# A change to a kernel

A Trainium2 kernel in raw Bass. Each change is traced through the code before it is run; then its result is given, and at the end why.

## The inputs

The reference program's inputs, by name, type and shape:

~~~text
x: float32 [8, 128, 512]
ctx_4096: float32 [8, 128, 512]
fside_Bx32xSxS2_0: float32 [8, 32, 128, 128]
mask_BxSxS2_bk0: bool [8, 128, 128]
L0_attn_up_w: float32 [128, 512]
L0_attn_gate_w: float32 [128, 512]
L0_attn_local_point: float32 [128]
L0_attn_local_approx_output: float32 [512, 128]
L0_attn_fuse_weight: float32 [512, 128, 6]
L0_attn_discount_factor: float32 [6]
L0_attn_ffn_gate_w: float32 [1248, 512]
L0_attn_ffn_up_w: float32 [1248, 512]
L0_attn_ffn_down_w: float32 [512, 1248]
L0_xattn_Wq: float32 [512, 4096]
L0_xattn_Wk: float32 [512, 4096]
L0_xattn_Wv: float32 [512, 4096]
L0_xattn_Wo: float32 [4096, 512]
L0_ffn_W_org: float32 [512, 512]
L0_ffn_lora_down: float32 [8, 512, 64]
L0_ffn_lora_up: float32 [8, 64, 512]
L0_ffn_lora_keys: float32 [8, 128]
L0_ffn_Wq: float32 [128, 512]
L1_attn_qkv_w: float32 [12288, 512]
L1_attn_out_w: float32 [512, 4096]
L1_attn_gate_w: float32 [4096, 512]
L1_attn_norm_w: float32 [4096]
L1_xattn_Wq: float32 [512, 512]
L1_xattn_Wk: float32 [512, 128]
L1_xattn_Wv: float32 [512, 128]
L1_xattn_Wo: float32 [512, 512]
L1_ffn_weight_q3: int8 [8192, 12]
L1_ffn_weight_norm: float32 [8192, 1]
L1_ffn_bias: float32 [512]
~~~

## The kernel

This version passes the check below. Parts that the changes do not touch are left out, as marked.

~~~python
import numpy as np
import concourse.bass as bass
from concourse import mybir
from contextlib import ExitStack
FP32 = mybir.dt.float32
F32R = mybir.dt.float32r
I32 = mybir.dt.int32
U8 = mybir.dt.uint8
ACT = mybir.ActivationFunctionType
ALU = mybir.AluOpType
AX = mybir.AxisListType
P = 128
B, S, D = 8, 128, 512
T = B * S
KC = D // P
HALF = T // 2
HB = B // 2
NSLOT, PIECE = 5, 1024
TAYLOR = 7
FG = 5
FPAD = FG * 256
HG = 16
E, R = 8, 64
KVH, GQ, HD = 8, 4, 16
EPS = 1e-5
MASKED = 1e30
PJ_PER = dict(ln=B, taylor=4, ffn=FG * 8, l0x=HG * 16, l0f=8, l1a=HG * 20, l1xv=4, l1x=4 * KC, l1f=4)
PJ_ORDER = ["ln0", "taylor", "ffn", "ln1", "l0x", "ln2", "l0f", "ln3", "l1a", "ln4", "l1xv", "l1x", "l1f", "ln5"]
OU_PER = dict(taylor=B, ffn=FG * B, l0x=HG * B, l0f=2 * B, l1a=HG * B, l1x=B, l1f=B)
OU_ORDER = ["taylor", "ffn", "l0x", "l0f", "l1a", "l1x", "l1f"]
CONSTS_IN = ["identity", "local_point", "discount", "bias", "lora_keys", "lora_wq", "expert_rows", "norm_w",
             "one", "block_mask", "q3", "q3_norm"]
FFN_STEPS = [("F", 0), ("F", 1), ("O", 0), ("F", 2), ("O", 1), ("F", 3), ("O", 2), ("O", 3)]
# ... lines 34 to 38 left out
def halves(engine, groups, half):
    last = groups - 1
    half((0, 0), None)
    with engine.Fori(0, last) as i:
        half((i, 1), (i, 0))
        half((i + 1, 0), (i, 1))
    half((last, 1), (last, 0))
    half(None, (last, 1))
def pairs(engine, pair):
    pair(0, True, False)
    with engine.Fori(1, B // 2 - 1) as i:
        pair(i, False, False)
    pair(B // 2 - 1, False, True)
def starts(order, per):
    at, out = 0, {}
    for name in order:
        out[name] = at
        at += per["ln" if name[:2] == "ln" else name]
    return out
PJ = starts(PJ_ORDER, PJ_PER)
HI = starts(PJ_ORDER, {k: v if k in ("ln", "l1x", "l1f") else 2 if k == "l1xv" else 0 for k, v in PJ_PER.items()})
OU = starts(OU_ORDER, OU_PER)
SC = dict(l0x=0, l1a=HG * B, l1x=2 * HG * B)
PV = dict(l0x=0, l1a=HG * B, l1x=2 * HG * B)
TP = dict(l0x=0, l1x=HG * B)
SLOT = dict(
    taylor=[0] * 5,
# ... lines 66 to 70 left out
    l1x=[3 + FG + 2 * HG, 2 + FG + 2 * HG, 2 + FG + 2 * HG, 2 + 2 * HG, 2 + HG],
    l1x_o=[3 + FG + 2 * HG, 3 + 2 * HG],
)
def build(nc, a):
    ctx = ExitStack()
    with ctx:
        def sb(name, shape, dt=FP32):
            return ctx.enter_context(nc.sbuf_tensor(name, shape, dt))
        def psum(name):
            return ctx.enter_context(nc.psum_tensor(name, [P, 512], FP32))
        def sem(name):
            return ctx.enter_context(nc.semaphore(name))
        RAW = sb("raw", [P, NSLOT, PIECE])
        WH = sb("w_hi", [P, NSLOT, PIECE], F32R)
        WL = sb("w_lo", [P, NSLOT, PIECE], F32R)
        X = sb("x", [P, B, D])
        XTH = sb("xt_hi", [P, KC, T], F32R)
        XTL = sb("xt_lo", [P, KC, T], F32R)
        with ExitStack() as shared:
            Y = shared.enter_context(nc.sbuf_tensor("y", [P, B, D], FP32))
            SQ = shared.enter_context(nc.sbuf_tensor("sumsq", [P, B, 256], FP32))
            G = shared.enter_context(nc.sbuf_tensor("gate", [P, 2, 512], FP32))
            F = shared.enter_context(nc.sbuf_tensor("silu", [P, 2, 512], FP32))
        CH = sb("ctx_hi", [P, KC, T], F32R)
        CL = sb("ctx_lo", [P, KC, T], F32R)
        NA = 3840
        with ExitStack() as shared:
            QK = shared.enter_context(nc.sbuf_tensor("queries_keys", [P, 4, 512], FP32))
            VT = shared.enter_context(nc.sbuf_tensor("values", [P, HB, 256], FP32))
            TA = shared.enter_context(nc.sbuf_tensor("probs_turned", [P, 2, 256], FP32))
        AH = sb("act_hi", [P, NA], F32R)
        AL = sb("act_lo", [P, NA], F32R)
        with ExitStack() as shared:
            FS = shared.enter_context(nc.sbuf_tensor("side", [P, 2, HB, 2, S], FP32))
        KXH = sb("keys_hi", [P, 2, 512], F32R)
        KXL = sb("keys_lo", [P, 2, 512], F32R)
        with ExitStack() as shared:
            M = shared.enter_context(nc.sbuf_tensor("mask_bias", [P, B, S], FP32))
            MI = shared.enter_context(nc.sbuf_tensor("mask_int", [P, B, S // 4], I32))
            QI = shared.enter_context(nc.sbuf_tensor("q3_int", [P, 4, 64, 3], I32))
        VP = sb("values_padded", [P, 2, PIECE], F32R)
        PR = sb("probs", [P, 2, 512])
        DT = sb("decay", [P, 256])
        IDN = sb("identity", [P, P])
        BIAS = sb("bias", [P, D])
        Q3 = sb("q3_packed", [P, 4, 16 * 3], I32)
        QN = sb("q3_norm", [P, 4, 16])
        QT = sb("q3_tmp", [P, 4, 64], I32)
        QU = sb("q3_tmp2", [P, 4, 64], I32)
        QN2 = sb("q3_norm2", [P, 64])
        ST = sb("bn_stats", [P, B, 6])
        MV = sb("bn_mean_var", [P, B, 2])
        VE = sb("var_eps", [P, B])
        SD = sb("std", [P, B])
        RS = sb("rstd", [P, B])
        LP = sb("local_point", [P, 1])
        DC = sb("discount", [P, 6])
        CE = sb("coef_exp", [P, 6])
        MX = sb("row_max", [P, 4, 4])
        NM = sb("neg_max", [P, 4, 4])
        SU = sb("row_sum", [P, 4, 2])
        SM = sb("row_sum_min", [P, 2])
        RC = sb("row_recip", [P, 8])
        KEYS = sb("lora_keys", [P, E])
        LQ = sb("lora_wq", [P, KC, P])
        SEL = sb("expert_rows", [E, KC, P])
        XM = sb("x_sum", [P, KC, B])
        XM2 = sb("x_sum_lo", [P, KC, B])
        XM3 = sb("x_sum_all", [P, KC, B])
        LQT = sb("lora_q", [P, B])
        LS = sb("lora_exp", [B, E])
        LSM = sb("lora_stats", [B, 4])
        LCO = sb("lora_coef", [B, E])
        LCT = sb("lora_coef_t", [E, B])
        LCR = sb("lora_coef_rows", [P, KC, B])
        NW = sb("norm_w", [P, 2 * HG])
        ONE = sb("one", [P, 1])
        BM = sb("block_mask", [P, GQ])
        SS = sb("mean_sq", [P, B])
        SSD = sb("mean_sq_std", [P, B])
        YR = sb("y_scale", [P, B])
        pj = [psum("pj0"), psum("pj1")]
        sc = [psum("sc0"), psum("sc1")]
        tp = psum("tp")
# ... lines 155 to 167 left out
        pj_full, pj_hi, pj_done = sem("pj_full"), sem("pj_hi"), sem("pj_done")
        ou_full, x_done = sem("ou_full"), sem("x_done")
        sc_full, sc_done = sem("sc_full"), sem("sc_done")
        tp_full, pt_hi, tp_done = sem("tp_full"), sem("pt_hi"), sem("tp_done")
        pv_full, ct_hi, pv_done = sem("pv_full"), sem("ct_hi"), sem("pv_done")
# ... lines 173 to 182 left out
        pads_zero, pad_ready, on_done, lx_pn = (sem(n) for n in ("pads_zero", "pad_ready", "on_done", "lx_pn"))
        kr_full, kr_hi, kr_lo, kx_ready, lx_max, lx_nm, lx_exp, lx_rc, lx_on = (sem(n) for n in
            ("kr_full", "kr_hi", "kr_lo", "kx_ready", "lx_max", "lx_nm", "lx_exp", "lx_rc", "lx_on"))
        dq, w_deq, bias_added = sem("dq"), sem("w_deq"), sem("bias_added")
        def f32(ap):
            return ap.bitcast(FP32)
        def wslot(t, s, cols):
            return t[:, s, :].rearrange("p (c n) -> p c n", n=cols)
        def wpair(t, s, cols):
            return t[:, s:s + 2, :].rearrange("p s (c n) -> p (s c) n", n=cols)
        def heads_of(which, h, j):
            return QK[:, 2 * which + h, j * S:(j + 1) * S]
        def tile_b(t):
            return t[:, 3584:3840]
        def grp(t, m):
            return t[:, m * 512:(m + 1) * 512]
        def q1(t, c):
            return t[:, c * 256:(c + 1) * 256]
        V1 = 1024
        PT1 = V1 + B * P
        ON1 = PT1 + 1024
        SUMS = SU[:, :, :].rearrange("p a b -> p (a b)")
        PADS = [(WH[:, 4, :], WL[:, 4, :]), (VP[:, 0, :], VP[:, 1, :])]
        FSF = FS[:, :, :, :, :].rearrange("p a b h s -> p (a b h s)")
        TY = [FSF[:, n * 512:(n + 1) * 512] for n in range(4)]
        MF = M[:, :, :].rearrange("p b s -> p (b s)")
        GT = [FSF[:, 0:256], FSF[:, 256:512]]
        SQT = [FSF[:, 512:768], FSF[:, 768:1024]]
        HF = [MF[:, 0:512], MF[:, 512:1024]]
        SG = PR[:, 0, :]
        def part(t, j):
            return t[:, j // 2, (j % 2) * 256:(j % 2 + 1) * 256]
        def score(j):
            return sc[j // 2][:, (j % 2) * 256:(j % 2 + 1) * 256]
        def turned_probs(j):
            return tp[:, (j % 2) * 256:(j % 2 + 1) * 256]
        def nth(base, i, per, j):
            return i * per + (base + j), (base + j) % 2
# ... lines 221 to 223 left out
        CONSTS = [IDN[:], LP[:], DC[:], BIAS[:], KEYS[:], LQ[:], SEL[:], NW[:], ONE[:], BM[:], Q3[:], QN[:]]
        @block.sync
        def _(sp):
            def load(s, k, src):
                if not isinstance(k, int) or k > 0:
                    sp.wait_ge(w_ready[s], k)
                sp.dma_start(RAW[:, s, :], src).then_inc(w_in[s], 16)
            def load_ctx(n, c):
                if n or c >= 2:
                    sp.wait_ge(c_ready, KC * n + max(c - 1, 0))
                sp.dma_start(FSF[:, (c % 2) * T:(c % 2 + 1) * T], a["ctx_t"][c]).then_inc(c_in[c % 2], 16)
# ... lines 235 to 253 left out
            with sp.Fori(0, HG) as i:
                for s in range(4):
                    load(s, i + SLOT["l0x"][s], a["l0x_w"][bass.ds(i, 1), s].rearrange("a p n -> (a p) n"))
                for hf in range(2):
                    sp.wait_ge(sx_nm, i * B + (hf + 1) * HB)
                    sp.dma_start(FS[:, hf].rearrange("p b h s -> p (b h s)"),
                                 a["side"][bass.ds(i, 1), hf].rearrange("a p n -> (a p) n")).then_inc(fs_in[hf], 16)
            for s in range(NSLOT):
                load(s, SLOT["l0f"][s], a["l0f_w"][s])
# ... lines 263 to 281 left out
        def _(pool):
            def hold(*waits):
                for s, v in waits:
                    pool.wait_ge(s, v)
                pool.sem_inc(passed, 1)
            def split_lo(s, k):
                pool.wait_ge(w_hi[s], k + 1)
                pool.tensor_tensor(WL[:, s, :], RAW[:, s, :], f32(WH[:, s, :]), ALU.subtract).then_inc(w_ready[s], 1)
            def split(s, k, free=None):
                pool.wait_ge(w_in[s], k * 16 + 16)
                hold(*([free] if free else []))
                pool.tensor_tensor(WH[:, s, :], RAW[:, s, :], ONE[:].broadcast_to((P, PIECE)), ALU.mult).then_inc(w_hi[s], 1)
                pool.wait_ge(w_hi[s], k + 1)
                pool.tensor_tensor(WL[:, s, :], RAW[:, s, :], f32(WH[:, s, :]), ALU.subtract).then_inc(w_ready[s], 1)
            def split_ctx(n):
                for c in range(KC):
                    src = FSF[:, (c % 2) * T:(c % 2 + 1) * T]
                    pool.wait_ge(c_in[c % 2], 16 * (2 * n + c // 2 + 1))
                    pool.tensor_tensor(CH[:, c, :], src, ONE[:].broadcast_to((P, T)), ALU.mult).then_inc(c_hi, 1)
                    pool.wait_ge(c_hi, KC * n + c + 1)
                    pool.tensor_tensor(CL[:, c, :], src, f32(CH[:, c, :]), ALU.subtract).then_inc(c_ready, 1)
            pool.wait_ge(consts_in, 16 * len(CONSTS))
            for s in range(NSLOT):
# ... lines 305 to 313 left out
            def add_masks(i):
                for hf in range(2):
                    pool.wait_ge(fs_in[hf], i * 16 + 16)
                    for h in range(2):
                        pool.tensor_tensor(FS[:, hf, :, h, :], FS[:, hf, :, h, :], M[:, hf * HB:(hf + 1) * HB, :],
                                           ALU.add).then_inc(fm_ready[hf], 1)
# ... lines 320 to 340 left out
                    split_lo(s, i + SLOT["l1a"][s])
            for s in (0, 1, 3, 2, 4):
                split_lo(s, SLOT["l1x"][s])
            pool.wait_ge(la_y, B)
            split_ctx(1)
            pool.wait_ge(pj_full, PJ["l1xv"] + 4)
            for pads in PADS:
                pool.wait_ge(w_deq, 1)
                for t in pads:
                    pool.memset(f32(t), 0.0).then_inc(pads_zero, 1)
            pool.wait_ge(pads_zero, 4)
            pool.wait_ge(pj_done, PJ["l1xv"] + 4)
            pool.wait_ge(kr_lo, 2 * KC)
            def pair(i, first, last):
                def pad_values(bb):
                    hold((pv_full, i * 16 + (PV["l1x"] + 8 * bb - 8)))
                    for t, pad in zip((AH, AL), PADS[bb % 2]):
                        src = f32(t[:, bass.ds(i * 256 + (V1 + bb * P), P)]).rearrange("p (k w) -> p k w", w=HD)
                        pool.tensor_tensor(pad.rearrange("p (k w) -> p k w", w=P)[:, :, 0:HD], src,
                                           ONE[:].unsqueeze(2).broadcast_to((P, KVH, HD)), ALU.mult).then_inc(pad_ready, 1)
                def block_keys(n, part):
                    t, kx = ((CH, KXH), (CL, KXL))[part]
                    if part == 0:
                        hold((sc_full, i * 16 + (SC["l1x"] + 2 * n - 2)))
                    keys = f32(t[:, n % KC, bass.ds(i * 256 + n // KC * S, S)])
                    pool.tensor_tensor(kx[:, n % 2, :].rearrange("p (j s) -> p j s", j=GQ),
                                       keys.unsqueeze(1).broadcast_to((P, GQ, S)),
                                       BM[:].unsqueeze(2).broadcast_to((P, GQ, S)), ALU.mult).then_inc(kx_ready, 1)
                if first:
                    for n in range(2):
                        block_keys(n, 0)
                        block_keys(n, 1)
                    pad_values(0)
                for m in range(16):
                    hold((lx_rc, i * 16 + (m + 1)))
                    p = PR[:, m % 2, :].rearrange("p (h s) -> p h s", h=GQ)
                    pool.tensor_tensor(p, p, RC[:, m % 2 * GQ:(m % 2 + 1) * GQ].unsqueeze(2).broadcast_to((P, GQ, S)),
                                       ALU.mult).then_inc(lx_pn, 1)
                    if not (last and m >= 12):
                        block_keys(m // 2 + 2, m % 2)
                    if m == 6:
                        pad_values(1)
                    if m == 14 and not last:
                        pad_values(2)
            pairs(pool, pair)
        @block.tensor
        def _(pe):
            def mm3(out, w, x, first=True, last=True):
                (wh, wl), (xh, xl) = w, x
                pe.matmul(out, wh, xh, start=first, stop=False)
                pe.matmul(out, wh, xl, start=False, stop=False)
                return pe.matmul(out, wl, xh, start=False, stop=last)
            def pj_free(n):
                if not isinstance(n, int) or n >= 2:
                    pe.wait_ge(pj_done, n - 1)
            def ou_free(n):
                if not isinstance(n, int) or n >= 2:
                    pe.wait_ge(x_done, n - 1)
            def layer_norm(l):
                for b in range(B):
                    n = PJ[f"ln{l}"] + b
                    pe.wait_ge(ln_x, B * l + b + 1)
                    pj_free(n)
                    for c in range(KC):
                        last = pe.transpose(pj[n % 2][:, c * P:(c + 1) * P], PR[:, b % 2, c * P:(c + 1) * P], IDN[:])
                    last.then_inc(pj_full, 1)
            def project(fill, w, x, width=512):
                n, bank = fill
                pj_free(n)
                for c in range(KC):
                    last = mm3(pj[bank][:, 0:width], w(c), x(c), c == 0, c == KC - 1)
                last.then_inc(pj_full, 1)
            def both(ts, f):
                return tuple(f(t) for t in ts)
            XT, C, W, A = (XTH, XTL), (CH, CL), (WH, WL), (AH, AL)
            def wide(x, hf):
                return lambda c: both(x, lambda t: t[:, c, hf * HALF:(hf + 1) * HALF])
            def rows(x, b):
                return lambda c: both(x, lambda t: t[:, c, b * S:(b + 1) * S])
            def wcols(s, j, cols=256, width=P):
                return lambda c: both(W, lambda t: wslot(t, s, cols)[:, c, j * width:(j + 1) * width])
            def wrows(s):
                return lambda c: both(W, lambda t: wpair(t, s, 512)[:, c, :])
            def ready(s, k):
                pe.wait_ge(w_ready[s], k + 1)
# ... lines 426 to 622 left out
            for hf in range(2):
                if hf:
                    for f in range(2):
                        n, bank = nth(PJ["l1xv"], 0, 0, 2 + f)
                        pj_free(n)
                        for b in range(HB):
                            last = pe.transpose(pj[bank][:, b * S:(b + 1) * S], TY[f][:, b * S:(b + 1) * S], IDN[:])
                        last.then_inc(pj_full, 1)
                for m, bank in enumerate(key_banks[hf]):
                    if hf and m >= 2:
# ... lines 633 to 639 left out
            def pair(i, first, last):
                def queries(f):
                    w = lambda c: both(W, lambda t: wpair(t, 0, 512)[:, c, f % KC * P:(f % KC + 1) * P])
                    x = lambda c: both(XT, lambda t: t[:, c, bass.ds(i * 256 + f // KC * 256, 256)])
                    project(nth(PJ["l1x"], i, KC, f), w, x, 256)
                def scores(m):
                    bb, c, u = m // 8 % 2, m // 2 % 4, m % 2
                    n, bank = nth(SC["l1x"], i, 16, m)
                    if m % 16 in (0, 2, 4, 6):
                        pe.wait_ge(pj_done, i * KC + (PJ["l1x"] + m // 16 * KC + c + 1))
                    if u == 0:
                        pe.wait_ge(kx_ready, i * 16 + (2 * (m // 2) + 2))
                    pe.wait_ge(lx_exp, i * 16 + (m + 1))
                    r = slice(64 * u, 64 * u + 64)
                    mm3(sc[bank][:], both(A, lambda t: q1(t, c)[r, bb * S:(bb + 1) * S]),
                        both((KXH, KXL), lambda t: t[r, (m // 2) % 2, :])).then_inc(sc_full, 1)
                def transposes(m):
                    n, bank = nth(TP["l1x"], i, 16, m)
                    pe.wait_ge(lx_pn, i * 16 + (m + 1))
                    pe.wait_ge(tp_done, n + 2)
                    for h in range(GQ):
                        done = pe.transpose(tp[:, h * S:(h + 1) * S], PR[:, bank, h * S:(h + 1) * S], IDN[:])
                    done.then_inc(tp_full, 1)
                def values(m):
                    bb, k = m // 8, m % 8
                    out = (pv, ou[1])[bb % 2]
                    n, bank = nth(TP["l1x"], i, 16, m)
                    if k == 0:
                        pe.wait_ge(pad_ready, i * 4 + (2 * bb + 2))
                        if not (first and bb == 0):
                            pe.wait_ge(on_done, i * 2 + bb)
                    pe.wait_ge(tp_done, n + 3)
                    mm3(out[:], tuple(t[:, 112 * k:112 * k + P] for t in PADS[bb % 2]),
                        both(A, lambda t: t[:, PT1 + bank * 512:PT1 + (bank + 1) * 512]),
                        k == 0, k == 7).then_inc(pv_full, 1)
                def output(bb):
                    pe.wait_ge(on_done, i * 2 + (2 + bb))
                    pe.wait_ge(x_done, i * 2 + (OU["l1x"] + bb))
                    for c in range(KC):
                        done = mm3(ou[0][:], both(A, lambda t: t[:, ON1 + c * P:ON1 + (c + 1) * P]),
                                   wrows(2)(c), c == 0, c == KC - 1)
                    done.then_inc(ou_full, 1)
# ... lines 682 to 703 left out
            pairs(pe, pair)
            pe.wait_ge(w_deq, 1)
            for c in range(KC):
                n, bank = nth(PJ["l1f"], 0, 0, c)
                pj_free(n)
                for o in range(KC):
                    last = pe.transpose(pj[bank][:, o * P:(o + 1) * P], RAW[:, 0:2, :].rearrange("p s (o i) -> p (s o) i", i=512)[:, o, c * P:(c + 1) * P], IDN[:])
                last.then_inc(pj_full, 1)
            layer_norm(5)
            for b in range(B):
# ... lines 714 to 720 left out
        def _(act):
            def hi(fill, dst, src, scale=1.0):
                act.wait_ge(pj_full, fill[0] + 1)
                act.activation(dst, src, ACT.Copy, scale=scale).then_inc(pj_hi, 1)
            def layer_norm(l):
                act.wait_ge(ln_var, l + 1)
                act.activation(SD[:], VE[:], ACT.Sqrt).then_inc(ln_std, 1)
                for b in range(B):
                    n, bank = nth(PJ[f"ln{l}"], 0, 0, b)
                    hi((n, bank), XTH[:, :, b * S:(b + 1) * S], pj[bank][:].rearrange("p (c s) -> p c s", c=KC))
            def weight_hi(s, k):
                act.wait_ge(w_in[s], k * 16 + 16)
                act.wait_ge(w_hi[s], k)
                act.activation(WH[:, s, :], RAW[:, s, :], ACT.Copy).then_inc(w_hi[s], 1)
# ... lines 735 to 763 left out
            def l0x_half(now, before):
                for kind, n in L0X_STEPS:
# ... lines 766 to 772 left out
                    def exps(j):
                        act.wait_ge(sx_nm, i * B + (hf * HB + j + 9))
                        for h in range(2):
                            p = part(PR, j)[:, h * S:(h + 1) * S]
                            last = act.activation(p, p, ACT.Exp, bias=NM[:, j, h:h + 1], accum_out=SU[:, j, h:h + 1])
                        last.then_inc(sx_exp, 1)
# ... lines 779 to 800 left out
                    else:
                        act.wait_ge(pv_full, t + 1)
                        act.wait_ge(ou_full, t + OU["l0x"])
                        act.activation(tile_b(AH), pv[:, 0:256], ACT.Copy).then_inc(ct_hi, 1)
            halves(act, HG, l0x_half)
            layer_norm(2)
# ... lines 807 to 809 left out
            for hf in range(2):
                if hf:
                    act.wait_ge(ou_full, OU["l0f"] + B + HB)
                for e in range(KC):
                    n, bank = nth(PJ["l0f"], 0, 0, hf * 4 + e)
                    act.wait_ge(pj_done, n + 1)
                    act.activation(grp(AH, e), TY[bank], ACT.Copy).then_inc(lf_hi, 1)
            layer_norm(3)
            act.wait_ge(y_zero, 2)
            act.wait_ge(pv_done, PV["l1a"] + 1)
            def l1a_half(now, before):
                for kind, n in L1A_STEPS:
# ... lines 822 to 832 left out
                    elif kind == "F":
                        m, bank = nth(PJ["l1a"], i, 20, hf * 10 + n)
                        act.wait_ge(pj_full, m + 1)
                        if n in (4, 5):
                            if not isinstance(i, int) or i or hf:
                                act.wait_ge(la_gt, i * B + hf * HB)
                            act.activation(G[:, n - 4, :], pj[bank][:], ACT.Sigmoid).then_inc(la_sg, 1)
                        else:
                            x = n if n < 4 else n - 2
                            w = 512 if n < 4 else 256
                            act.activation(F[:, x % 2, 0:w], pj[bank][:, 0:w], ACT.Sigmoid).then_inc(la_sg, 1)
                        if hf and n in (1, 3, 5, 9):
                            slot = {1: 0, 3: 1, 5: 3, 9: 2}[n]
                            weight_hi(slot, i + (SLOT["l1a"][slot] + 1))
                    elif kind == "V":
                        bank = n % 2
                        act.wait_ge(la_gt, t + 1)
                        act.wait_ge(ou_full, t + OU["l1a"])
                        act.activation(tile_b(AH), GT[bank], ACT.Copy).then_inc(la_gfhi, 1)
                        act.wait_ge(la_sqa, t + 1)
                        act.activation(SQT[bank], pv[:, 0:256], ACT.Square).then_inc(pv_done, 1)
            halves(act, HG, l1a_half)
            act.wait_ge(la_v, 1)
            act.activation(SSD[:], SS[:], ACT.Sqrt).then_inc(la_a, 1)
            layer_norm(4)
            for hf in range(2):
                if hf:
                    for f in range(2):
                        fill = nth(PJ["l1xv"], 0, 0, 2 + f)
                        hi(fill, AH[:, V1 + f * HALF:V1 + (f + 1) * HALF], pj[fill[1]][:])
                act.wait_ge(kr_full, hf + 1)
                for m, bank in enumerate(key_banks[hf]):
                    act.activation(CH[:, m, hf * HALF:(hf + 1) * HALF], bank[:], ACT.Copy).then_inc(kr_hi, 1)
            for s in range(2, 4):
                act.wait_ge(w_in[s], (SLOT["l1x_o"][s - 2] + 1) * 16)
                act.activation(WH[:, s, :], RAW[:, s, :], ACT.Copy).then_inc(w_hi[s], 1)
            def pair(i, first, last):
                def queries(f):
                    fill = nth(PJ["l1x"], i, KC, f)
                    hi(fill, q1(AH, f % KC), pj[fill[1]][:, 0:256])
                def exps(m):
                    n, bank = nth(0, i, 16, m)
                    act.wait_ge(lx_nm, n + 1)
                    for h in range(GQ):
                        at = bank * GQ + h
                        done = act.activation(PR[:, bank, h * S:(h + 1) * S], sc[bank][:, h * S:(h + 1) * S], ACT.Exp,
                                              bias=NM[:, bank, h:h + 1], scale=HD ** -0.5,
                                              accum_out=SUMS[:, at:at + 1])
                    done.then_inc(lx_exp, 1)
                def heads(bb):
                    act.wait_ge(pv_full, i * 16 + (PV["l1x"] + 8 * bb + 8))
                    act.wait_ge(ou_full, i * 2 + (OU["l1x"] + bb))
                    act.activation(AH[:, ON1:ON1 + 512], (pv, ou[1])[bb % 2][:], ACT.Copy).then_inc(lx_on, 1)
                if first:
                    for c in range(KC):
                        queries(c)
                    exps(0)
                for m in range(16):
                    n, bank = nth(TP["l1x"], i, 16, m)
                    if not (last and m == 15):
                        exps(m + 1)
                    if m == 0 and not first:
                        queries(3)
                    if m in (10, 12, 14) and not last:
                        queries(KC + (m - 10) // 2)
                    act.wait_ge(tp_full, n + 1)
                    act.wait_ge(pv_full, i * 16 + (PV["l1x"] + m - 1))
                    act.activation(AH[:, PT1 + bank * 512:PT1 + (bank + 1) * 512], tp[:], ACT.Copy).then_inc(pt_hi, 1)
                    if m == 1 and not first:
                        heads(-1)
                    if m == 9:
                        heads(0)
                if last:
                    heads(1)
# ... lines 907 to 912 left out
        def _(dve):
            def lo(fill, hi_at, dst, src, hi_part, scale=None):
                dve.wait_ge(pj_hi, hi_at + 1)
                if scale is None:
                    dve.tensor_tensor(dst, src, f32(hi_part), ALU.subtract).then_inc(pj_done, 1)
                else:
                    dve.scalar_tensor_tensor(dst, src, scale, f32(hi_part), ALU.mult, ALU.subtract).then_inc(pj_done, 1)
            def add_output(n, bank, dst):
                dve.wait_ge(ou_full, n + 1)
                dve.tensor_tensor(dst, dst, ou[bank][:], ALU.add).then_inc(x_done, 1)
            def add_output_b(n, bank, b):
                add_output(n, bank, X[:, b, :])
            def add_last(n, bank, b):
                add_output(n, bank, X[:, b, :])
                dve.wait_ge(x_done, n + 1)
                dve.bn_stats(ST[:, b, :], X[:, b, :]).then_inc(ln_stat, 1)
            def layer_norm(l):
                if l == 4:
                    dve.wait_ge(la_y, B)
                elif l:
                    dve.wait_ge(x_done, OU[{1: "l0x", 2: "l0f", 3: "l1a", 5: "l1f"}[l]])
                if l in (0, 4):
                    for b in range(B):
# ... lines 936 to 945 left out
                def turned(b):
                    n, bank = nth(PJ[f"ln{l}"], 0, 0, b)
                    at = (slice(None), slice(None), slice(b * S, (b + 1) * S))
                    lo((n, bank), HI[f"ln{l}"] + b, XTL[at], pj[bank][:].rearrange("p (c s) -> p c s", c=KC), XTH[at])
                for b in range(B):
                    if b >= 2:
                        dve.wait_ge(pj_full, PJ[f"ln{l}"] + b - 1)
                    dve.tensor_scalar(PR[:, b % 2, :], X[:, b, :], MV[:, b, 0:1], RS[:, b:b + 1],
                                      ALU.subtract, ALU.mult).then_inc(ln_x, 1)
                    if b >= 2:
                        turned(b - 2)
                turned(B - 2)
                turned(B - 1)
            def dequantise():
                steps = [0]
                def step(ins):
                    steps[0] += 1
                    ins.then_inc(dq, 1)
                    dve.wait_ge(dq, steps[0])
                SHR, SHL, AND, OR = ALU.logical_shift_right, ALU.logical_shift_left, ALU.bitwise_and, ALU.bitwise_or
                step(dve.tensor_copy(QI[:], Q3[:].bitcast(U8).rearrange("p o (n k) -> p o n k", k=3)))
                byte = [QI[:, :, :, k] for k in range(3)]
                fields = [((0, 0, 7),), ((0, 3, 7),), ((0, 6, 3), (1, 1, 2)), ((1, 1, 7),), ((1, 4, 7),),
                          ((1, 7, 1), (2, 3, 1)), ((2, 2, 7),), ((2, 5, 7),)]
                dve.wait_ge(w_ready[0], SLOT["l1x"][0] + 1)
                dve.wait_ge(w_ready[1], SLOT["l1x"][1] + 1)
                w = RAW[:, 0:2, :].rearrange("p s (n v) -> p (s n) v", v=8)
                for v, field in enumerate(fields):
                    k, shift, mask = field[0]
                    step(dve.tensor_scalar(QT[:], byte[k], shift, mask, SHR, AND))
                    if len(field) > 1:
                        k, mask, shift = field[1]
                        step(dve.tensor_scalar(QU[:], byte[k], mask, shift, AND, SHL))
                        step(dve.tensor_tensor(QT[:], QT[:], QU[:], OR))
                    step(dve.tensor_copy(w[:, :, v], QT[:].rearrange("p o n -> p (o n)")))
                norm = QN[:].rearrange("p o g -> p (o g)")
                step(dve.tensor_tensor(QN2[:], norm, norm, ALU.add))
                wf = RAW[:, 0:2, :].rearrange("p s n -> p (s n)")
                wg = RAW[:, 0:2, :].rearrange("p s (g n) -> p (s g) n", n=32)
                step(dve.tensor_scalar(wf, wf, 1.0 / 7.0, None, ALU.mult))
                step(dve.tensor_tensor(wg, wg, QN2[:].unsqueeze(2).broadcast_to((P, 64, 32)), ALU.mult))
                dve.tensor_tensor(wg, wg, norm.unsqueeze(2).broadcast_to((P, 64, 32)), ALU.subtract).then_inc(w_deq, 1)
# ... lines 988 to 996 left out
            def taylor_outputs(hf):
                for b in range(HB):
                    dve.wait_ge(ou_full, OU["taylor"] + hf * HB + b + 1)
                    xb = X[:, hf * HB + b, :]
                    dve.tensor_tensor(xb, xb, taylor_banks[hf][b][:], ALU.add).then_inc(x_done, 1)
# ... lines 1002 to 1038 left out
                def chunk_lo(i, hf, j):
                    dve.wait_ge(ff_hi, i * 4 + (2 * hf + j + 1))
                    g = 2 * hf + j
                    dve.tensor_tensor(grp(AL, g), HF[j], f32(grp(AH, g)), ALU.subtract).then_inc(ff_lo, 1)
# ... lines 1043 to 1085 left out
                def normalise(i, hf, j):
                    t = i * B + (hf * HB + j)
                    dve.wait_ge(sx_exp, t + 1)
                    dve.tensor_scalar(SM[:], SU[:, j, :], 1e-30, None, ALU.max).then_inc(sx_sm, 1)
                    dve.wait_ge(sx_sm, t + 1)
                    dve.reciprocal(RC[:, 0:2], SM[:]).then_inc(sx_rc, 1)
                    dve.wait_ge(sx_rc, t + 1)
                    p = part(PR, j).rearrange("p (h s) -> p h s", h=2)
                    dve.tensor_tensor(p, p, RC[:, 0:2].unsqueeze(2).broadcast_to((P, 2, S)), ALU.mult).then_inc(sx_pn, 1)
# ... lines 1095 to 1160 left out
            def l1a_half(now, before):
                def decayed(i, hf, j):
                    t = i * B + (hf * HB + j)
                    if hf == 0 and j == 0:
                        dve.wait_ge(dt_in, i * 16 + 16)
                    dve.wait_ge(sc_full, i * B + (SC["l1a"] + hf * HB + 2 * (j // 2) + 2))
                    dve.tensor_tensor(part(PR, j), score(j), DT[:], ALU.mult).then_inc(sc_done, 1)
                for kind, n in L1A_STEPS:
                    if kind in "FS" and now:
# ... lines 1170 to 1175 left out
                    if kind == "F":
                        m, bank = nth(PJ["l1a"], i, 20, hf * 10 + n)
                        dve.wait_ge(la_sg, m + (1 - PJ["l1a"]))
                        if n in (4, 5):
                            g = G[:, n - 4, :]
                            dve.tensor_scalar(g, g, NW[:, bass.ds(i * 2 + (n - 4), 1)], None, ALU.mult).then_inc(pj_done, 1)
                        else:
                            x = n if n < 4 else n - 2
                            dst = QK[:, n, :] if n < 4 else VT[:, n - 6, :]
                            w = dst.shape[1]
                            dve.tensor_tensor(dst, F[:, x % 2, 0:w], pj[bank][:, 0:w], ALU.mult).then_inc(pj_done, 1)
                        if n in (6, 7):
                            decayed(i, hf, n - 4)
# ... lines 1189 to 1191 left out
                    elif kind == "V":
                        bank, b = n % 2, hf * HB + n
                        dve.wait_ge(pv_full, t + (PV["l1a"] + 1))
                        dve.tensor_tensor(GT[bank].rearrange("p (h s) -> p h s", h=2),
                                          pv[:, 0:256].rearrange("p (h s) -> p h s", h=2),
                                          G[:, :, n * S:(n + 1) * S], ALU.mult).then_inc(la_gt, 1)
                        dve.wait_ge(la_gfhi, t + 1)
                        dve.tensor_tensor(tile_b(AL), GT[bank], f32(tile_b(AH)), ALU.subtract).then_inc(la_gflo, 1)
                        dve.wait_ge(pv_done, t + (PV["l1a"] + 2))
                        dve.tensor_tensor(SQ[:, b, :], SQ[:, b, :], SQT[bank], ALU.add).then_inc(la_sqa, 1)
# ... lines 1202 to 1205 left out
            dve.wait_ge(la_ss, 1)
            dve.tensor_scalar(SS[:], tp[:, 0:B], 1.0 / (2 * HG * P), EPS, ALU.mult, ALU.add).then_inc(la_v, 1)
            dve.wait_ge(la_a, 1)
            dve.reciprocal(YR[:], SSD[:]).then_inc(la_v, 1)
            dve.wait_ge(la_v, 2)
            for b in range(B):
                dve.scalar_tensor_tensor(X[:, b, :], Y[:, b, :], YR[:, b:b + 1], X[:, b, :],
                                         ALU.mult, ALU.add).then_inc(la_y, 1)
            layer_norm(4)
            for hf in range(2):
                n, bank = nth(PJ["l1xv"], 0, 0, hf)
                dve.wait_ge(pj_full, n + 1)
                dve.tensor_copy(TY[hf], pj[bank][:]).then_inc(pj_done, 1)
            dequantise()
            for hf in range(2):
                if hf:
                    for f in range(2):
                        fill = nth(PJ["l1xv"], 0, 0, 2 + f)
                        at = slice(V1 + f * HALF, V1 + (f + 1) * HALF)
                        lo(fill, HI["l1xv"] + f, AL[:, at], pj[fill[1]][:], AH[:, at])
                at = slice(hf * HALF, (hf + 1) * HALF)
                for m, bank in enumerate(key_banks[hf]):
                    dve.wait_ge(kr_hi, hf * KC + m + 1)
                    dve.tensor_tensor(CL[:, m, at], bank[:], f32(CH[:, m, at]), ALU.subtract).then_inc(kr_lo, 1)
            for s in range(2, 4):
                dve.wait_ge(w_hi[s], SLOT["l1x_o"][s - 2] + 1)
                dve.tensor_tensor(WL[:, s, :], RAW[:, s, :], f32(WH[:, s, :]), ALU.subtract).then_inc(w_ready[s], 1)
            def pair(i, first, last):
                def queries(f):
                    fill = nth(PJ["l1x"], i, KC, f)
                    lo(fill, i * KC + (HI["l1x"] + f), q1(AL, f % KC), pj[fill[1]][:, 0:256], q1(AH, f % KC))
                def row_max(m):
                    n, bank = nth(SC["l1x"], i, 16, m)
                    dve.wait_ge(sc_full, n + 1)
                    dve.tensor_reduce(MX[:, bank, :], sc[bank][:].rearrange("p (h s) -> p h s", h=GQ),
                                      axis=AX.X, op=ALU.max).then_inc(lx_max, 1)
                    dve.wait_ge(lx_max, i * 16 + (m + 1))
                    dve.tensor_scalar(NM[:, bank, :], MX[:, bank, :], -HD ** -0.5, None, ALU.mult).then_inc(lx_nm, 1)
                def row_recip(m):
                    dve.wait_ge(lx_exp, i * 16 + (m + 3))
                    at = slice(m % 2 * GQ, (m % 2 + 1) * GQ)
                    dve.reciprocal(RC[:, at], SUMS[:, at]).then_inc(lx_rc, 1)
                def turned_lo(m):
                    n, bank = nth(0, i, 16, m)
                    dve.wait_ge(pt_hi, n + 1)
                    at = slice(PT1 + bank * 512, PT1 + (bank + 1) * 512)
                    dve.tensor_tensor(AL[:, at], tp[:], f32(AH[:, at]), ALU.subtract).then_inc(tp_done, 1)
                def heads(bb):
                    dve.wait_ge(lx_on, i * 2 + (bb + 1))
                    at = slice(ON1, ON1 + 512)
                    dve.tensor_tensor(AL[:, at], (pv, ou[1])[bb % 2][:], f32(AH[:, at]), ALU.subtract).then_inc(on_done, 1)
                def add(bb):
                    n = i * 2 + (OU["l1x"] + bb)
                    rows = X[:, bass.ds(i * 2 + bb, 1), :].rearrange("p a d -> p (a d)")
                    add_output(n, 0, rows)
                    dve.wait_ge(x_done, n + 1)
                    dve.bn_stats(ST[:, bass.ds(i * 2 + bb, 1), :].rearrange("p a d -> p (a d)"), rows).then_inc(ln_stat, 1)
                if first:
                    for c in range(KC):
                        queries(c)
                    row_max(0)
                for m in range(16):
                    if not (last and m == 15):
                        row_max(m + 1)
                    row_recip(m)
                    if not (first and m == 0):
                        turned_lo(m - 1)
                    if m == 0 and not first:
                        queries(3)
                    if m in (10, 12, 14) and not last:
                        queries(KC + (m - 10) // 2)
                    if m == 2 and not first:
                        heads(-1)
                    if m == 10:
                        heads(0)
                    if m == 5 and not first:
                        add(-1)
                    if m == 13:
                        add(0)
                if last:
                    turned_lo(15)
                    heads(1)
                    add(1)
            pairs(dve, pair)
            for c in range(KC):
                fill = nth(PJ["l1f"], 0, 0, c)
                lo(fill, HI["l1f"] + c, wpair(WL, 0, 512)[:, c, :], pj[fill[1]][:], wpair(WH, 0, 512)[:, c, :])
# ... lines 1293 to 1299 left out
def arr(a):
    return np.ascontiguousarray(a)
def blocks(w):
    return w.reshape(-1, P, w.shape[-1]).transpose(1, 0, 2)
def kernel(**inputs):
# ... lines 1305 to 1314 left out
    for dst, src in zip(fp, (g[L0 + "ffn_gate_w"], g[L0 + "ffn_up_w"], g[L0 + "ffn_down_w"].T)):
        dst[:src.shape[0]] = src
    def in_cols(w):
        return w.reshape(-1, 256, KC, P).transpose(0, 3, 2, 1).reshape(-1, P, PIECE)
    def out_rows(w):
        return w.reshape(-1, 2, P, 512).transpose(0, 2, 1, 3).reshape(-1, P, PIECE)
    def square(w):
        return blocks(w).reshape(P, 2, PIECE).transpose(1, 0, 2)
# ... lines 1323 to 1336 left out
    l1x = np.concatenate([square(g[X1 + "Wq"]), square(wk), blocks(wv).reshape(1, P, PIECE), square(wo)])
# ... lines 1338 to 1358 left out
    for name, v in arrays.items():
        v = arr(v)
        sent["in_" + name] = v
        aps[name] = nc.dram_tensor("in_" + name, v.shape, mybir.dt.from_np(v.dtype), kind="ExternalInput").ap()
    aps["out"] = nc.dram_tensor("out_x", (B, S, D), FP32, kind="ExternalOutput").ap()
# ... lines 1364 to 1367 left out
~~~

## The check

Each version is built for the chip and then run in the instruction-level simulator with its race detector on. The run must end, and the outputs must be finite and agree with the reference within bounds. A version can fail by a data race, a semaphore race, a deadlock, NaN or inf, wrong values, a read of memory that it has not written, or a refusal by the build. The simulator fills memory that was never written with NaN and refuses most reads of bytes that still belong to an earlier tile. The race detector takes semaphore waits and drains, with what follows from them, as order. Queue order serves between TensorE's matmuls and transposes, except in the row-tile case below; on another engine it does not order a compute instruction's write after an earlier compute instruction's read, whatever the distance. It also counts as data races, when nothing orders them, two engines on one PSUM bank and 32-partition quadrant, reads included; two matmuls from different row tiles of one tiling mode into one bank and quadrant; and two Pool instructions in which different Q7 cores both read or both write the same 16 partitions, the cores being counted from each operand's start partition. A wait on an engine's compute instruction covers its earlier compute instructions. Most reads of SBUF or PSUM bytes last written under another tensor's name are refused, padding included.

## Change 1, to the kernel above

~~~diff
--- before.py
+++ after.py
@@ -56,7 +56,7 @@
         at += per["ln" if name[:2] == "ln" else name]
     return out
 PJ = starts(PJ_ORDER, PJ_PER)
-HI = starts(PJ_ORDER, {k: v if k in ("ln", "l1x", "l1f") else 2 if k == "l1xv" else 0 for k, v in PJ_PER.items()})
+HI = starts(PJ_ORDER, {k: v if k in ("ln", "l1x", "l1f") else 0 for k, v in PJ_PER.items()})
 OU = starts(OU_ORDER, OU_PER)
 SC = dict(l0x=0, l1a=HG * B, l1x=2 * HG * B)
 PV = dict(l0x=0, l1a=HG * B, l1x=2 * HG * B)
@@ -98,6 +98,8 @@
             QK = shared.enter_context(nc.sbuf_tensor("queries_keys", [P, 4, 512], FP32))
             VT = shared.enter_context(nc.sbuf_tensor("values", [P, HB, 256], FP32))
             TA = shared.enter_context(nc.sbuf_tensor("probs_turned", [P, 2, 256], FP32))
+        with ExitStack() as shared:
+            AF = shared.enter_context(nc.sbuf_tensor("act_whole", [P, NA], FP32))
         AH = sb("act_hi", [P, NA], F32R)
         AL = sb("act_lo", [P, NA], F32R)
         with ExitStack() as shared:
@@ -108,7 +110,7 @@
             M = shared.enter_context(nc.sbuf_tensor("mask_bias", [P, B, S], FP32))
             MI = shared.enter_context(nc.sbuf_tensor("mask_int", [P, B, S // 4], I32))
             QI = shared.enter_context(nc.sbuf_tensor("q3_int", [P, 4, 64, 3], I32))
-        VP = sb("values_padded", [P, 2, PIECE], F32R)
+        VP = sb("values_padded", [P, 2, PIECE])
         PR = sb("probs", [P, 2, 512])
         DT = sb("decay", [P, 256])
         IDN = sb("identity", [P, P])
@@ -202,7 +204,7 @@
         PT1 = V1 + B * P
         ON1 = PT1 + 1024
         SUMS = SU[:, :, :].rearrange("p a b -> p (a b)")
-        PADS = [(WH[:, 4, :], WL[:, 4, :]), (VP[:, 0, :], VP[:, 1, :])]
+        PADS = [VP[:, 0, :], VP[:, 1, :]]
         FSF = FS[:, :, :, :, :].rearrange("p a b h s -> p (a b h s)")
         TY = [FSF[:, n * 512:(n + 1) * 512] for n in range(4)]
         MF = M[:, :, :].rearrange("p b s -> p (b s)")
@@ -344,20 +346,18 @@
             pool.wait_ge(la_y, B)
             split_ctx(1)
             pool.wait_ge(pj_full, PJ["l1xv"] + 4)
-            for pads in PADS:
-                pool.wait_ge(w_deq, 1)
-                for t in pads:
-                    pool.memset(f32(t), 0.0).then_inc(pads_zero, 1)
-            pool.wait_ge(pads_zero, 4)
+            pool.wait_ge(w_deq, 1)
+            for pad in PADS:
+                pool.memset(pad, 0.0).then_inc(pads_zero, 1)
+            pool.wait_ge(pads_zero, 2)
             pool.wait_ge(pj_done, PJ["l1xv"] + 4)
             pool.wait_ge(kr_lo, 2 * KC)
             def pair(i, first, last):
                 def pad_values(bb):
                     hold((pv_full, i * 16 + (PV["l1x"] + 8 * bb - 8)))
-                    for t, pad in zip((AH, AL), PADS[bb % 2]):
-                        src = f32(t[:, bass.ds(i * 256 + (V1 + bb * P), P)]).rearrange("p (k w) -> p k w", w=HD)
-                        pool.tensor_tensor(pad.rearrange("p (k w) -> p k w", w=P)[:, :, 0:HD], src,
-                                           ONE[:].unsqueeze(2).broadcast_to((P, KVH, HD)), ALU.mult).then_inc(pad_ready, 1)
+                    src = AF[:, bass.ds(i * 256 + (V1 + bb * P), P)].rearrange("p (k w) -> p k w", w=HD)
+                    pool.tensor_tensor(PADS[bb % 2].rearrange("p (k w) -> p k w", w=P)[:, :, 0:HD], src,
+                                       ONE[:].unsqueeze(2).broadcast_to((P, KVH, HD)), ALU.mult).then_inc(pad_ready, 1)
                 def block_keys(n, part):
                     t, kx = ((CH, KXH), (CL, KXL))[part]
                     if part == 0:
@@ -665,13 +665,13 @@
                     out = (pv, ou[1])[bb % 2]
                     n, bank = nth(TP["l1x"], i, 16, m)
                     if k == 0:
-                        pe.wait_ge(pad_ready, i * 4 + (2 * bb + 2))
+                        pe.wait_ge(pad_ready, i * 2 + (bb + 1))
                         if not (first and bb == 0):
                             pe.wait_ge(on_done, i * 2 + bb)
                     pe.wait_ge(tp_done, n + 3)
-                    mm3(out[:], tuple(t[:, 112 * k:112 * k + P] for t in PADS[bb % 2]),
-                        both(A, lambda t: t[:, PT1 + bank * 512:PT1 + (bank + 1) * 512]),
-                        k == 0, k == 7).then_inc(pv_full, 1)
+                    pe.matmul(out[:], PADS[bb % 2][:, 112 * k:112 * k + P],
+                              AF[:, PT1 + bank * 512:PT1 + (bank + 1) * 512],
+                              start=k == 0, stop=k == 7).then_inc(pv_full, 1)
                 def output(bb):
                     pe.wait_ge(on_done, i * 2 + (2 + bb))
                     pe.wait_ge(x_done, i * 2 + (OU["l1x"] + bb))
@@ -859,7 +859,8 @@
                 if hf:
                     for f in range(2):
                         fill = nth(PJ["l1xv"], 0, 0, 2 + f)
-                        hi(fill, AH[:, V1 + f * HALF:V1 + (f + 1) * HALF], pj[fill[1]][:])
+                        act.wait_ge(pj_full, fill[0] + 1)
+                        act.activation(AF[:, V1 + f * HALF:V1 + (f + 1) * HALF], pj[fill[1]][:], ACT.Copy).then_inc(pj_done, 1)
                 act.wait_ge(kr_full, hf + 1)
                 for m, bank in enumerate(key_banks[hf]):
                     act.activation(CH[:, m, hf * HALF:(hf + 1) * HALF], bank[:], ACT.Copy).then_inc(kr_hi, 1)
@@ -897,7 +898,7 @@
                         queries(KC + (m - 10) // 2)
                     act.wait_ge(tp_full, n + 1)
                     act.wait_ge(pv_full, i * 16 + (PV["l1x"] + m - 1))
-                    act.activation(AH[:, PT1 + bank * 512:PT1 + (bank + 1) * 512], tp[:], ACT.Copy).then_inc(pt_hi, 1)
+                    act.activation(AF[:, PT1 + bank * 512:PT1 + (bank + 1) * 512], tp[:], ACT.Copy).then_inc(tp_done, 1)
                     if m == 1 and not first:
                         heads(-1)
                     if m == 9:
@@ -1218,11 +1219,6 @@
                 dve.tensor_copy(TY[hf], pj[bank][:]).then_inc(pj_done, 1)
             dequantise()
             for hf in range(2):
-                if hf:
-                    for f in range(2):
-                        fill = nth(PJ["l1xv"], 0, 0, 2 + f)
-                        at = slice(V1 + f * HALF, V1 + (f + 1) * HALF)
-                        lo(fill, HI["l1xv"] + f, AL[:, at], pj[fill[1]][:], AH[:, at])
                 at = slice(hf * HALF, (hf + 1) * HALF)
                 for m, bank in enumerate(key_banks[hf]):
                     dve.wait_ge(kr_hi, hf * KC + m + 1)
@@ -1245,11 +1241,6 @@
                     dve.wait_ge(lx_exp, i * 16 + (m + 3))
                     at = slice(m % 2 * GQ, (m % 2 + 1) * GQ)
                     dve.reciprocal(RC[:, at], SUMS[:, at]).then_inc(lx_rc, 1)
-                def turned_lo(m):
-                    n, bank = nth(0, i, 16, m)
-                    dve.wait_ge(pt_hi, n + 1)
-                    at = slice(PT1 + bank * 512, PT1 + (bank + 1) * 512)
-                    dve.tensor_tensor(AL[:, at], tp[:], f32(AH[:, at]), ALU.subtract).then_inc(tp_done, 1)
                 def heads(bb):
                     dve.wait_ge(lx_on, i * 2 + (bb + 1))
                     at = slice(ON1, ON1 + 512)
@@ -1268,8 +1259,6 @@
                     if not (last and m == 15):
                         row_max(m + 1)
                     row_recip(m)
-                    if not (first and m == 0):
-                        turned_lo(m - 1)
                     if m == 0 and not first:
                         queries(3)
                     if m in (10, 12, 14) and not last:
@@ -1283,7 +1272,6 @@
                     if m == 13:
                         add(0)
                 if last:
-                    turned_lo(15)
                     heads(1)
                     add(1)
             pairs(dve, pair)
~~~

### Trace

1. The diff in order:
- `HI`: the `l1xv` share of `pj_hi` goes from 2 to 0.
- New `AF` [P, 3840] FP32, in a stack that closes before `AH` is allocated.
- `VP` becomes FP32. `PADS` becomes its two slots, no longer using `WH`/`WL` slot 4.
- Pool: two memsets instead of four, `pads_zero` wait 2. `pad_values` reads `AF` and increments `pad_ready` once.
- PE `values`: `pad_ready` wait `i * 2 + (bb + 1)`, one FP32 matmul instead of three.
- ACT `l1xv` fills 2 and 3: they write `AF` and increment `pj_done` directly.
- ACT turned copy: it writes `AF` and increments `tp_done` instead of `pt_hi`.
- DVE: the `l1xv` `lo` calls and all `turned_lo` calls go.

2. Where does `AF` sit? It takes 3840 * 4 = 15360 bytes. The older shared group takes 8192 + 4096 + 2048 = 14336. Both start where `AH` starts, and `AH` takes 15360, so `AF` lies exactly on `AH`. No permanent space is added, and `VP` keeps 8192 bytes.

3. Who names each column? ACT writes `AF` 1024 to 2047 (values) and 2048 to 3071 (turned probabilities). In this phase `AH` is used at 0 to 1023 and 3072 to 3583. Pool and PE read the middle ranges as `AF`. The last `pad_values` reads at 768 + 1024 + 128 = 1920 up to 2048. No read crosses names.

4. Does `VP` get written too early over `QI` (bytes 5120 to 8191 of that region)? Pool first waits for `w_deq` 1, the last step of `dequantise`. `pads_zero` then reaches 2 through two memsets. The window `112 * k` ends at 784 + 128 = 912, inside 1024. Each pad is zeroed whole before its first 16-column writes.

5. `pad_ready` counts: the first pair does `pad_values(0)`, (1), (2). PE waits 1 for i=0, bb=0, 2 for bb=1, then 3 for i=1, bb=0, which is the earlier `pad_values(2)`. At i=3 the waits are 7 and 8, and the total is 3 + 2 + 2 + 1 = 8. Counts agree.

6. Operands: both matmul inputs are FP32, with stationary [128, 128], moving [128, 512] and output one 2 KiB bank. The first has `start`, the eighth `stop`. Pool touches only SBUF. Nothing here breaks a stated rule.

7. `pj_hi`: ACT drops two increments for `l1xv`, and `HI` for `l1x` and later falls by two. The query subtracts wait for the matching numbers.

8. `tp_done`: ACT now increments once per m. PE `transposes(m)` waits `n + 2`, so it waits for the copy of m-1. `values(m)` waits `n + 3`, the copy of m. The copy of m waits for `tp_full` n+1, produced after that earlier wait, so each increment is chained to the one before. Reuse of an `AF` half is held by `pv_full` at `PV + m - 1`, which covers `values(m - 2)`. This chain is sound.

9. Did `turned_lo` carry another order? `row_recip(m)` writes the `RC` bank that Pool read at m-2. It waits for `lx_exp` of `exps(m)`. On ACT, `exps(m)` follows the copy of m-2, which waited for `tp_full`, and PE waited for `lx_pn` before those transposes. The check lets a wait cover earlier work of the engine, so the `RC` reuse closes. At the end, `heads(1)` waits for `lx_on`, which follows ACT's copy of m=15 and hence the last `PR` transposes. That protects `layer_norm(5)` writing `PR`.

10. Could PE write `tp` while DVE still subtracts a key bank? Pool waits for `kr_lo` 8 before any `kx_ready`; scores, exponentials, `lx_pn` and transposes follow. That is closed too.

11. `pj_done` in `l1xv`: let K = `PJ["l1xv"]`. DVE makes D1 and D2 with `tensor_copy(TY[hf], ...)`. ACT now makes A1 and A2 after fills 2 and 3; formerly DVE made all four in one queue. PE fill 2 has `pj_free(K + 2)`, a wait for K+1. Fill 3 has `pj_free(K + 3)`, a wait for K+2.

12. Which increments can meet K+2? D1 gives K+1. PE then fills bank of fill 2 from `TY[0]` and raises `pj_full` to K+3. ACT waits only `act.wait_ge(pj_full, fill[0] + 1)`, which is K+3, copies, and increments. If D2 is still pending, A1 takes `pj_done` to K+2. PE passes the wait meant for D2, reads `TY[1]` possibly unwritten for this phase, and overwrites the bank DVE is still reading.

13. Is D2 ordered before A1 by another printed line? ACT in hf=0 waits `kr_full` 1 and copies key banks. The printed PE guard in the key loop opens only for `hf and m >= 2`, after the fills. PE's `pj_free` before fill 2 asks for D1 alone. D2 waits for `pj_full` K+2, but nothing printed waits for D2. `w_deq` would cover it, yet only Pool and later PE code wait there. The rest of PE's value and key setup is left out; a wait there for K+2 would close this, but none is printed.

14. The later waits: `l1x` fill 0 waits K+3 and fill 1 waits K+4. The first query subtract waits for `pj_hi`, which follows A2 on ACT, and DVE itself has passed D2. Pool's wait for K+4 therefore needs all four. The ambiguity is confined to fill 3.

15. Weighing: in time D2 is normally well ahead, so values would probably be right, but order is what the detector asks for. D2 and A1 come from different engines with no printed edge between them, and either meets the wait for K+2. The possible bank and `TY[1]` races follow from that same wait. The forecast is a semaphore race on `pj_done`, with the left-out PE setup as the main doubt.

Verdict before the run: it fails with a semaphore race (chance of passing: 35 in 100).

### Result

The version failed with a semaphore race.

~~~text
SemaphoreRace: Activation (I-6070) increments semaphore 137:pj_done from 670 to 671 and is not ordered after PE (I-3953)'s wait for it >= 670, which can be met by DVE (I-8036) (incremented it to 670) and also by this update: on hardware the wait may pass after either.
~~~

## Trying a fix

Step 12 found this fault. With `PJ["l1xv"]` = 668, PE's wait for 670 is fill 3's; the DVE increment to 670 is D2, and Activation's, from 670 to 671, is A1. A repair can order A1 after D2. A `pj_done` wait of `fill[0]`, 670 then 671, before each copy does that.

~~~diff
--- before.py
+++ after.py
@@ -861,4 +861,5 @@
                         fill = nth(PJ["l1xv"], 0, 0, 2 + f)
                         act.wait_ge(pj_full, fill[0] + 1)
+                        act.wait_ge(pj_done, fill[0])
                         act.activation(AF[:, V1 + f * HALF:V1 + (f + 1) * HALF], pj[fill[1]][:], ACT.Copy).then_inc(pj_done, 1)
                 act.wait_ge(kr_full, hf + 1)
~~~

A1 now comes after both increments that PE's wait for 670 counts, so it can no longer stand in for D2. A2 likewise follows A1. No total changes. D2 needs only fills 0 and 1, so the new wait should not close a cycle. The remaining risk is a fault hidden behind this one, in the left-out key setup or in the new `tp_done` chain, though the printed waits there look complete. Chance of passing: 85 in 100.

The patched version passed the check.

The pass confirms that ordering both ACT copies behind `fill[0]` closes the fault; the patched version was not run on a chip. It is a cure: A1 follows D2, whichever comes first in time otherwise. It gives up A1 running beside a pending D2. The second wait, for 671, asks only for A1 on the same queue, and no run tested it alone. A PE wait for 670 before fill 670 would also serve, unrun.

## Why change 1 failed

The rule that decides the case is the check's rule for a wait for at least a count: an increment that the wait did not count, and that could stand in for one that it counted, must be ordered after the wait, or after the increments that it counted. Before the change DVE made all four `l1xv` increments in its own order, so none could stand in for an older one.

A chip can be harmed too: on the printed lines PE may write the bank while DVE reads it, which the Trainium skill's PSUM page calls a collision with an error and wrong data, and may read an unfinished `TY[1]`. That harm is not run.

The trace in hindsight. The forecast was right. Steps 11 and 12 decided it and hold. One phrase of step 13 is false, "nothing printed waits for D2": PE fill 3 waits for K+2, Pool waits for `PJ["l1xv"] + 4`, and Pool waits for `w_deq`. What holds is that no printed wait for D2 precedes A1. The result settles the doubt about the left-out PE setup: no line there orders A1 after the wait for 670 or after D2. Steps 8 and 9 take the starting values of `tp_done` and `lx_exp` from left-out lines; the patched version's pass supports them in the simulator only.

To carry over. When some releases of a shared counting semaphore move to another engine, check for each wait for at least a count that a moved increment which the wait does not count is ordered after the wait, or after the increments that it counts, those still pending on the first engine included. A wait on the mover's own fill need not order it behind that older release or behind the consumer's wait for it.
